# A change to a kernel

A Trainium2 kernel in Tile. Each change is traced through the code before it is run; then its result is given, and at the end why.

## The inputs

From the reference program:

~~~python
kernel_name = 'mk_cond_resid_d1_seqx_r2_324d77'
_drawn_inputs = setup_inputs
def setup_inputs(seed: int=0):
    np.random.seed(seed)
    _w = jnp.asarray
    def _rec_inputs():
        import jax
        import jax.numpy as jnp
        _rk = jax.random.key(seed)
        x = 7.22e-05 + 1 * jax.random.normal(jax.random.fold_in(_rk, 1), (16, 512, 1024), jnp.float32)
        _lenS = 512 - jax.random.randint(jax.random.fold_in(_rk, 7), (16,), 0, max(1, 512 // 4) + 1, jnp.int32)
        _lenS2 = 512 - jax.random.randint(jax.random.fold_in(_rk, 8), (16,), 0, max(1, 512 // 4) + 1, jnp.int32)
        cond_2048 = jax.random.bernoulli(jax.random.fold_in(_rk, 11), 0.5063, (16, 1024)).astype(jnp.float32)
        return (x, cond_2048)
    x, cond_2048 = _rec_inputs()
    def _L0_cond_setup():
        import jax, jax.numpy as jnp
        import numpy as np
        NH = 8
        NEG = -1e+30
        key = jax.random.key(seed)
        k1, k2, k3, k4 = jax.random.split(key, 4)
        B, D, T = (4, 512, 1024)
        x = jax.random.normal(k1, (B, D, T), dtype=jnp.float32)
        mask = jax.random.randint(k2, (B, T), 0, 2).astype(jnp.float32)
        lim = float(np.sqrt(6.0 / (D + D)))
        Wq = jax.random.uniform(k3, (D, D), dtype=jnp.float32, minval=-lim, maxval=lim)
        Wo = jax.random.uniform(k4, (D, D), dtype=jnp.float32, minval=-lim, maxval=lim)
        return {'x': x, 'mask': mask, 'Wq': Wq, 'Wo': Wo}
    _L0_cond_all = _L0_cond_setup()
    _L0_cond_in = {k: v for k, v in _L0_cond_all.items() if k in ('Wq', 'Wo')}
    del _L0_cond_all
    return {'x': x, 'cond_2048': cond_2048, 'L0_cond_Wq': _L0_cond_in['Wq'], 'L0_cond_Wo': _L0_cond_in['Wo']}
def setup_inputs(seed=0):
    import zlib
    import numpy as np
    out = dict(_drawn_inputs(seed))
    spreads = {}
    factors = {}
    for name, (base, spread) in spreads.items():
        noise = np.random.default_rng([zlib.crc32(name.encode()), seed]).standard_normal(out[name].shape)
        drawn = base * np.exp(spread * noise) if base else spread * noise
        out[name] = jnp.asarray(drawn.astype(out[name].dtype))
    for name, factor in factors.items():
        out[name] = (out[name] * factor).astype(out[name].dtype)
    return out
~~~

## The kernel

This version passes the check below. Parts that the changes do not touch are left out, as marked.

~~~python
from contextlib import ExitStack, contextmanager
import numpy as np
import concourse.bacc as bacc
import concourse.bass as bass
import concourse.tile as tile
from concourse import mybir
from concourse.bass_utils import run_bass_kernel_spmd
from concourse.masks import make_identity
F32 = mybir.dt.float32
F32R = mybir.dt.float32r
F16 = mybir.dt.float16
I32 = mybir.dt.int32
AF = mybir.ActivationFunctionType
ALU = mybir.AluOpType
AX = mybir.AxisListType
PS = bass.MemoryType.PSUM
P = 128
D = 512
T = 1024
H = 8
DK = 64
NP = H // 2
DC = D // P
TB = T // P
SCALE = 0.125
NEG = -1.0e30
C = 544
CT = C - 512
CX = 560
HG = H // 2
NB = TB + 1
NMIN = 384
MMAX = 18.0
LIFT = 15 * float(np.log(2.0))
MMIN = 2.0 ** -13
SX = 256.0
SW = 4096.0
XMAX = 32768.0
WMAX = 16384.0
HPO = 300
RATES = {"T": 1.0, "D": 0.55, "A": 0.3, "X": 0.3}
MOST = {"T": 2.0, "D": 1.3, "A": 1.1, "X": 1.0}
APART = 2.4
class Fast:
    def __init__(self, ctx, tc, x, x_nat, mask_t, wq_t, wo_t, out):
        self.tc, self.nc = tc, tc.nc
        self.x, self.x_nat, self.out = x, x_nat, out
        self.B = B = x.shape[0] // T
        self.wide = [C if b < 5 else 528 if b < B - 2 else 512 for b in range(B)]
        self.kept = [C if b < B - 2 else 512 for b in range(B)]
        pool = lambda name, bufs, **k: ctx.enter_context(tc.tile_pool(name=name, bufs=bufs, **k))
        self.const = pool("const", 1)
        self.one = pool("one", 1)
        self.dram = pool("dram", 8, space=bass.MemoryType.DRAM)
        self.ps_s = pool("ps_s", 1, space=PS)
        self.ps_m = pool("ps_m", 3, space=PS)
        self.S = self.ps_s.tile([P, 5 * 512], F32, tag="s", name="pss")
        self.st = {}
        self.last_pe = None
        self.scatters = []
        self.exp, self.pool = [], []
        self.paced, self.beat = False, None
        self.urgent, self.spare = [], []
        self.lines, self.credit = {k: [] for k in RATES}, {k: 0.0 for k in RATES}
        self.idle, self.now, self.many = 0.0, 0.0, 9
        self.w, self.raw = {}, {}
        self.src = {"q": wq_t, "o": wo_t}
        self.setup(mask_t)
    def sb(self, shape, dt, tag, bufs=1):
        return self.one.tile(shape, dt, tag=tag, bufs=bufs, name=tag)
    def pm(self, shape):
        return self.ps_m.tile(shape, F32, tag="m", name="pm")
    def then(self, i):
        if self.last_pe is not None:
            self.tc.add_manual_dep(i.ins, self.last_pe.name,
                                   mybir.DependencyInfo(mybir.DependencyClass.NoSync, mybir.DependencyReason.DATA),
                                   reason="products keep the order of the text")
        self.last_pe = self.pe = i.ins
        return i
    def mm(self, out, lhsT, rhs, start=True, stop=True):
        return self.then(self.nc.tensor.matmul(out, lhsT=lhsT, rhs=rhs, start=start, stop=stop))
    def tr(self, out, x, ident):
        return self.then(self.nc.tensor.transpose(out, x, ident))
    def setup(self, mask_t):
        nc, const = self.nc, self.const
        B = self.B
        fixed = self.fixed = lambda name, shape, dt=F32: const.tile(shape, dt, name=name)
# ... lines 88 to 95 left out
        def iota(name, shape, pattern, base=0, mult=0, dt=F32):
            t = fixed(name, shape, dt)
            nc.gpsimd.iota(t, pattern=pattern, base=base, channel_multiplier=mult,
                           allow_small_or_imprecise_dtypes=True)
            return t
# ... lines 101 to 103 left out
        self.io128 = iota("io128", [P, P], [[1, P]], 0, 0, F16)
        self.ident = fixed("ident", [P, P])
        make_identity(nc, self.ident)
        self.slot5 = iota("slot5", [P, 5], [[P, 5]], 0, 1)
        self.row = iota("row", [P, C - NMIN], [[1, C - NMIN]], NMIN, 0)
# ... lines 109 to 123 left out
    def setup2(self):
        nc, fixed = self.nc, self.fixed
        self.quad = fixed("quad", [P, HG])
        nc.vector.tensor_reduce(self.quad, self.ident.rearrange("p (r t) -> p r t", r=HG), AX.X, ALU.add)
        self.X = [fixed("X%d" % k, [P, 2 * DC, CX], F16) for k in range(2)]
        for x in self.X:
            nc.gpsimd.memset(x[:, :, C + 1:], 0.0)
        self.rcol = fixed("rcol", [P, P])
        self.smcol = fixed("smcol", [P, P])
        for t in (self.rcol, self.smcol):
            nc.gpsimd.memset(t, 0.0)
        self.id16 = fixed("id16", [P, P], F16)
        nc.vector.tensor_copy(self.id16, self.ident)
        self.big = fixed("big", [P, self.B + 2 * DC])
        self.half = fixed("half", [P, 2])
# ... lines 139 to 144 left out
        self.sel[16] = fixed("sel16", [P, 1, H])
        nc.vector.tensor_reduce(self.sel[16][:, 0], self.ident.rearrange("p (h t) -> p h t", h=H), AX.X, ALU.add)
        for n in (32, 16):
            self.hm[n] = fixed("hm%d" % n, [P, 2])
            nc.vector.tensor_reduce(self.hm[n], self.ident.rearrange("p (r k t) -> p k r t", k=2, t=n), AX.XY, ALU.add)
        self.rem = fixed("rem", [P, P])
        nc.gpsimd.iota(self.rem.rearrange("p (r t) -> p r t", t=32), pattern=[[0, HG], [1, 32]], base=512, channel_multiplier=0,
                       allow_small_or_imprecise_dtypes=True)
        nc.vector.tensor_tensor(self.rem, self.rem, self.ident, ALU.mult)
        self.tokt[32] = fixed("tokt32", [P, 1])
        nc.vector.tensor_reduce(self.tokt[32], self.rem, AX.X, ALU.add)
        self.tokt[16] = fixed("tokt16", [P, 1])
        nc.vector.scalar_tensor_tensor(self.tokt[16], self.hm[16][:, 1:2], -16.0, self.tokt[32], ALU.mult, ALU.add)
    def load(self, name, c, half=None, after=None):
        if name not in self.w:
            self.w[name] = tuple(self.fixed("w" + name + k, [P, DC, D], F16) for k in "hl")
        cols = slice(0, D) if half is None else slice(half * D // 2, (half + 1) * D // 2)
        raw = self.sb([P, D], F32, "xa", 16)[:, cols]
        self.once(self.nc.sync.dma_start(out=raw, in_=self.src[name][c * P:(c + 1) * P, cols]), after)
        self.raw[name, c, half] = raw, cols
    def split(self, name, c, half=None):
        self.drip(("s", name), 0.65, lambda: self.split_now(name, c, half), "A")
    def split_now(self, name, c, half):
        nc = self.nc
        raw, cols = self.raw[name, c, half]
        hi, lo = (w[:, c, cols] for w in self.w[name])
        with self.behind(*self.exp):
            nc.scalar.activation(hi, raw, AF.Copy, scale=SW)
        nc.vector.scalar_tensor_tensor(lo, raw, SW, hi, ALU.mult, ALU.subtract)
    def order(self):
        nc, B = self.nc, self.B - 2
# ... lines 176 to 195 left out
    def permute(self):
        nc, B = self.nc, self.B - 2
        at, mh = self.at16, self.later16
        each = self.sb([P, B, TB, B], F16, "ch")
        self.once(nc.vector.tensor_tensor(each, at.unsqueeze(2).broadcast_to([P, B, TB, B]),
                                mh.rearrange("p b j -> p j b").unsqueeze(1).broadcast_to([P, B, TB, B]), ALU.mult), self.beat)
        with nc.allow_low_precision(reason="one of the terms is 0 or 1, the others are 0"):
            nc.vector.tensor_reduce(self.later16, each, AX.X, ALU.add)
    def active(self, b0, b1):
        nc = self.nc
        if b0:
            mh = self.later16[:, b0 - 2:b1 - 2]
            self.act = mh, mh
            return
        B = b1 - b0
        mb = self.sb([P, B, TB], F32, "sc", 3)
        nc.vector.tensor_scalar(mb, self.mt[:, b0:b1], 0.5, None, ALU.is_gt)
        mh = self.sb([P, B, TB], F16, "mh")
        nc.vector.tensor_copy(mh, mb)
        self.act = mb, mh
    def slots(self, b0, b1):
        nc = self.nc
        B = b1 - b0
        NC = B * TB
# ... lines 220 to 223 left out
        self.mm(pr, lhsT=self.tri, rhs=mh, start=True, stop=False)
# ... lines 225 to 251 left out
        nc.vector.tensor_tensor(oh, hi.unsqueeze(2).broadcast_to([P, NC, NB]),
                                self.ionb.unsqueeze(1).broadcast_to([P, NC, NB]), ALU.is_equal)
        for b in range(B):
            nc.vector.tensor_tensor(self.oht[:, b0 + b], oh[:, b * TB:(b + 1) * TB, :],
                                    self.tok.unsqueeze(2).broadcast_to([P, TB, NB]), ALU.mult)
    def facts(self, b0, b1):
        self.facts_sums(b0, b1)
        self.facts_end(b0, b1)
    def facts_sums(self, b0, b1):
        nc = self.nc
        B = b1 - b0
# ... lines 263 to 277 left out
    def facts_end(self, b0, b1):
        nc = self.nc
        B = b1 - b0
        ok = self.ok[:, b0:b1]
        t = self.sb([P, B], F32, "sc", 3)
        pe = self.pm([P, B])
        self.mm(pe, lhsT=self.on16, rhs=self.whole_masks, start=True, stop=True)
        with self.hurry():
            nc.vector.tensor_scalar(t, pe, float(T), None, ALU.is_equal)
        nc.vector.tensor_tensor(ok, ok, t, ALU.mult)
    def hot(self, b):
        nc = self.nc
        self.drip(("h", b), 1.2, lambda: self.hot_now(b))
    def hot_now(self, b):
        nc = self.nc
        ol = self.st[b]["ol"] = self.sb([P, TB, P], F16, "tmp", 2)
        lo = self.lo[:, b]
        nc.vector.tensor_tensor(ol, self.io128.unsqueeze(1).broadcast_to([P, TB, P]),
                                lo.unsqueeze(2).broadcast_to([P, TB, P]), ALU.is_equal)
    def index(self, b):
        nc = self.nc
        self.need(("h", b))
        s = self.st[b]
        ol = s["ol"]
        pi = self.pm([P, NB])
        for j in range(TB):
            self.mm(pi, lhsT=ol[:, j, :], rhs=self.oht[:, b, j, :], start=(j == 0), stop=(j == TB - 1))
        s["idx"] = self.sb([P, NB], I32, "idx", 7)
        base = float(b * T) if b < 2 else self.base[:, b - 2:b - 1]
        i = s["at"] = nc.vector.tensor_scalar(s["idx"], pi, base, None, ALU.add).ins
        with self.behind(i):
            group = self.group[b]
            if b == group[-1] and self.kept[b] > 512:
                s["tails"] = self.sb([P, 1], I32, "tails", 3)
                for k, o in enumerate(group):
                    nc.vector.tensor_copy(s["tails"][k * CT:(k + 1) * CT], self.st[o]["idx"][:CT, 4:5])
            A = s["A"] = self.wide[b]
# ... lines 315 to 320 left out
    def behind(self, *ins):
        with ExitStack() as st:
            for i in ins:
                st.enter_context(self.tc.issue_after(i))
            yield
    def once(self, dma, after):
        if after is not None:
            self.tc.add_manual_dep(dma.ins, after.name,
                                   mybir.DependencyInfo(mybir.DependencyClass.Sync, mybir.DependencyReason.DATA),
                                   reason="other transfers come first")
    def warm(self, n):
        t = self.pm([P, P])
        for _ in range(n):
            self.mm(t, lhsT=self.on16, rhs=self.on16)
    def post(self, transfer, before=None, urgent=True):
        if self.paced:
            (self.urgent if urgent else self.spare).append([before, transfer])
        else:
            if before:
                before()
            transfer()
    def drip(self, key, cost, f, line="D", wait=0.0):
        if self.paced:
            self.lines[line].append((key, cost, f, self.now + wait))
        else:
            f()
    def pop(self, name, k=0):
        x = self.lines[name].pop(k)
        self.credit[name] -= x[1]
        x[2]()
    def need(self, key):
        for name, line in self.lines.items():
            while True:
                k = next((k for k, x in enumerate(line) if x[0] == key), None)
                if k is None:
                    break
                self.pop(name, k)
    def after(self, t):
        self.idle += t
        self.now += t
        self.issue()
        for name, line in self.lines.items():
            self.credit[name] = min(self.credit[name] + RATES[name] * t, MOST[name])
            while True:
                k = next((k for k, x in enumerate(line) if x[3] <= self.now), None)
                if k is None or line[k][1] > self.credit[name]:
                    break
                self.pop(name, k)
    def issue(self):
        line = self.urgent or self.spare
        if self.paced and self.idle < (APART if len(self.urgent) + len(self.spare) < self.many else APART / 2):
            return
        if line:
            self.idle = 0.0
            before, transfer = line.pop(0)
            if before:
                before()
            transfer()
        if self.spare and self.spare[0][0]:
            self.spare[0][0]()
            self.spare[0][0] = None
    def rows(self, idx, tile):
        n = idx.shape[0]
        with self.behind(*self.pool):
            dma = self.nc.gpsimd.indirect_dma_start(out=tile[:n], out_offset=None, in_=self.x,
                                                    in_offset=bass.IndirectOffsetOnAxis(ap=idx, axis=0))
        self.once(dma, self.beat)
        self.pool = [dma.ins]
        return tile
    def gather(self, b, j):
        self.post(lambda: self.gather_now(b, j))
    def gather_now(self, b, j):
        s = self.st[b]
        if j < 4:
            s["xa"].append(self.rows(s["idx"][:, j:j + 1], self.sb([P, D], F32, "xa", 16)))
        else:
            s["xt"] = self.rows(s["idx"][:s["A"] - 512, 4:5], self.sb([P, D], F32, "xt"))
    def start(self, b):
        s = self.st[b] = {"xa": [], "hl": [], "v": [], "c": [], "xm": [], "ps": {}, "edge": {}, "parts": []}
        s["ms2"] = self.sb([P, 2 * DC], F32, "ms2", 2)
    def load_half(self, b, k, after=None):
        c, h = k // 2, k % 2
        t = self.sb([P, T // 2], F32, *((("xm", 2), ("ub", 3), ("xi", 4), ("xi", 4))[k // 2 if b < 2 else 0]))
        self.once(self.nc.sync.dma_start(out=t, in_=self.x_nat[b, c * P:(c + 1) * P, h * T // 2:(h + 1) * T // 2]), after)
        self.st[b]["xm"].append(t)
    def sum_half(self, b, k):
        self.drip(("m", b), 1.0, lambda: self.sum_now(b, k), "A")
    def sum_now(self, b, k):
        s = self.st[b]
        with self.behind(*self.exp):
            self.nc.scalar.activation(s["xm"][k], s["xm"][k], AF.Copy, accum_out=s["ms2"][:, k:k + 1])
    def load_all(self, b, c, after=None):
        if c == 0:
            self.st[b]["row"] = self.nc.values_load(self.first_row[0:1, b - 2:b - 1], engines=[mybir.EngineType.SP], min_val=0,
                                                    max_val=self.B - 1, skip_runtime_bounds_check_because="a rank's batch is one of all")
        t = self.sb([P, T], F32, "xm", 2)
        src = self.x_nat[bass.ds(self.st[b]["row"], 1), c * P:(c + 1) * P, :].rearrange("o p t -> (o p) t")
        self.once(self.nc.sync.dma_start(out=t, in_=src), after)
        self.st[b]["xm"].append(t)
    def hurry(self):
        return self.tc.high_priority(offset=HPO)
    def xsplit(self, b, dst, src, scaled=False):
        nc = self.nc
        xh, xl = self.X[b % 2][:, :DC], self.X[b % 2][:, DC:]
        with self.hurry():
            if scaled:
                nc.vector.tensor_copy(xh[dst], src)
                nc.vector.tensor_tensor(xl[dst], src, xh[dst], ALU.subtract)
            else:
                nc.scalar.activation(xh[dst], src, AF.Copy, scale=SX)
                self.last_xs = nc.vector.scalar_tensor_tensor(xl[dst], src, SX, xh[dst], ALU.mult, ALU.subtract).ins
    def range_x(self, b, c):
        self.drip(("r", b), 0.65, lambda: self.range_now(b, c))
    def range_now(self, b, c):
        nc, s = self.nc, self.st[b]
        if c == 0:
            s["top4"] = self.sb([P, DC], F32, "top4", 2)
        self.once(nc.vector.tensor_reduce(s["top4"][:, c:c + 1], self.X[b % 2][:, c, :s["A"] + 1], AX.X, ALU.max, apply_absolute_value=True),
                  self.beat)
        if c == DC - 1:
            nc.vector.tensor_reduce(self.big[:, b:b + 1], s["top4"], AX.X, ALU.max)
    def range_w(self, name, c):
        self.drip(("w", name), 0.65, lambda: self.range_w_now(name, c))
    def range_w_now(self, name, c):
        k = self.B + DC * "qo".index(name) + c
        self.once(self.nc.vector.tensor_reduce(self.big[:, k:k + 1], self.w[name][0][:, c, :], AX.X, ALU.max, apply_absolute_value=True),
                  self.beat)
    def ranges(self):
        nc, B = self.nc, self.B
        ok = self.sb([P, B + 2 * DC], F16, "okr")
        nc.vector.tensor_scalar(ok[:, :B], self.big[:, :B], XMAX, None, ALU.is_le)
        nc.vector.tensor_scalar(ok[:, B:], self.big[:, B:], WMAX, None, ALU.is_le)
        pe = self.pm([P, B + 2 * DC])
        self.mm(pe, lhsT=self.on16, rhs=ok)
        least = self.sb([P, 1], F32, "okl")
        nc.vector.tensor_reduce(least, pe, AX.X, ALU.min)
        nc.vector.tensor_scalar(least, least, float(P), None, ALU.is_equal)
        nc.vector.tensor_scalar(self.ok, self.ok, least, None, ALU.mult)
    def xt(self, b, k):
        nc, s = self.nc, self.st[b]
        A = s["A"]
# ... lines 462 to 466 left out
        if n:
            x = s["xa"][k] if k < 4 else s["xt"]
            if b == 0:
                if k > 2:
# ... lines 471 to 480 left out
    def turn_x(self, b, k, n, x):
        nc, s = self.nc, self.st[b]
        hs = s["hs"][:n, k:k + 1]
        t = self.sb([P, 2, D], F16, "xs", 2)
        with self.behind(*self.exp):
            nc.scalar.activation(t[:n, 0], x[:n], AF.Copy, scale=hs)
        nc.vector.scalar_tensor_tensor(t[:n, 1], x[:n], hs, t[:n, 0], ALU.mult, ALU.subtract)
        nc.sync.dma_start(out=self.X[b % 2][:, :, k * P:k * P + n], in_=t[:n].rearrange("p k d -> p (k d)"), transpose=True)
    def mean_x(self, b):
        self.need(("m", b))
        nc, s = self.nc, self.st[b]
        A = s["A"]
# ... lines 493 to 501 left out
    def query(self, b, e, g):
        nc, s = self.nc, self.st[b]
        A = s["A"]
# ... lines 505 to 550 left out
    def value_sum(self, b, e):
        s = self.st[b]
        def add():
            self.once(self.nc.vector.tensor_tensor(s["v"][e], s["parts"][e][:, 0], s["parts"][e][:, 1], ALU.add), self.beat)
        def square_after():
            self.need(("va", b, e))
            with self.behind(*self.exp):
                self.squares(b, e)
        self.drip(("va", b, e), 0.65, add, "D", 5.5)
        self.drip(("v", b, e), 0.65, square_after, "A", 7.0)
    def squares(self, b, e):
        nc, s = self.nc, self.st[b]
        v = s["v"][e]
        sq = self.sb([P, 4 * P], F32, "tmp", 2)
        nc.scalar.activation(sq, v.rearrange("p k d -> p (k d)"), AF.Square)
        nc.vector.tensor_reduce(s["sd"][:, e, :], sq.rearrange("p (k d) -> p k d", d=DK), AX.X, ALU.add)
    def tails(self, b, es):
        nc, s = self.nc, self.st[b]
        A, n = s["A"], s["nt"]
# ... lines 570 to 579 left out
    def tail(self, b, e):
        nc, s = self.nc, self.st[b]
        A, n = s["A"], s["nt"]
        edge = s["edge"][e] = self.sb([P, 4, 2 * (C - 512)], F16, "edge", 5)[:, :, :2 * n].rearrange("p (h t) n -> p h t n", h=2)
        for h, at in enumerate((A - 2 * n, 0)):
            nc.vector.tensor_scalar(edge[:, h], s["hl"][e][:, :, at:at + 2 * n], self.half[:, h:h + 1], None, ALU.mult)
        nc.vector.tensor_tensor(s["tk"][:, e].rearrange("p t (h n) -> p t h n", h=2),
                                s["hl"][e][:, :, 512:512 + n].unsqueeze(2).broadcast_to([P, 2, 2, n]),
                                self.half.unsqueeze(1).unsqueeze(3).broadcast_to([P, 2, 2, n]), ALU.mult)
# ... lines 589 to 606 left out
    def peaks(self, b, es):
        nc, s = self.nc, self.st[b]
        for e in es:
            self.need(("v", b, e))
        g = slice(es[0], es[-1] + 1)
        sm = self.smcol[:, 2 * es[0]:2 * es[-1] + 2].rearrange("p (e h) -> p e h", h=2)
        nc.vector.tensor_reduce(sm, s["sd"][:, g, :].rearrange("p e (k h) -> p e h k", h=2), AX.X, ALU.max)
        if s["nt"]:
            nc.vector.tensor_tensor(sm, sm, s["sdt"][:, g], ALU.max)
    def top(self, b, es):
        nc, s = self.nc, self.st[b]
        pt = self.pm([P, P])
        self.tr(pt, self.smcol, self.ident)
        m = s["m"] = self.sb([P, 1], F32, "m", 2)
        with self.hurry():
            nc.vector.tensor_reduce(m, pt, AX.X, ALU.max)
# ... lines 623 to 627 left out
        self.mm(pb, lhsT=s["m"].broadcast_to([P, P]), rhs=self.ident[:, :H])
# ... lines 629 to 649 left out
    def padding(self, b, corr, nm):
        with self.behind(*self.exp):
            self.nc.scalar.activation(corr, nm, AF.Exp)
        self.nc.vector.tensor_scalar(corr, corr, self.npad[:, b:b + 1], None, ALU.mult)
    def pieces(self, off, A):
        cut = -(-off // 512) * 512
        if cut == off:
            cut += 512
        return [(0, min(A, cut - off))] + ([(cut - off, A)] if cut - off < A else [])
    def sums(self, b):
        s = self.st[b]
        if "z" not in s:
            s["z"] = self.sb([P, H, 4], F32, "z", 2)
            s["zt"] = self.sb([P, 2], F32, "zt", 2)
    def scores(self, b, p, half, between=None):
        nc, s = self.nc, self.st[b]
        A = s["A"]
# ... lines 667 to 698 left out
        A, n = s["A"], s["nt"]
# ... lines 700 to 723 left out
        A, n = s["A"], s["nt"]
# ... lines 725 to 736 left out
    def attend(self, b, p):
        nc, s = self.nc, self.st[b]
        A, nt = s["A"], s["nt"]
        CH = A // 2
        self.need(("va", b, p))
        self.need(("pt", b))
        c = self.sb([P, C], F32, "c", 5)
        for g in range(2):
            cols = slice(g * CH, (g + 1) * CH)
            po = self.pm([P, CH])
            for i in range(4):
                for k in range(2):
                    self.mm(po[k * DK:(k + 1) * DK], lhsT=s["v"][p][:, i, k * DK:(k + 1) * DK], rhs=s["ps"][p, i, k][:, cols],
                            start=(i == 0), stop=(i == 3 and not nt))
            if nt:
                n = min(6 * nt, P)
                self.mm(po, lhsT=s["vt"][:n, p], rhs=s["pt"][:n, p, cols], start=False, stop=(nt != CT))
                if nt == CT:
                    self.mm(po, lhsT=s["vt"][:DK, p], rhs=s["pu"][:, p, cols], start=False)
            with self.hurry():
                nc.scalar.copy(c[:, cols], po)
            self.after(2.0)
        s["c"].append(c)
    def recip_sums(self, b, es):
        nc, s = self.nc, self.st[b]
        self.need(("c", b))
        nt, corr = s["nt"], s["corr"]
        lo, hi = 2 * es[0], 2 * es[-1] + 2
        r = self.rcol[:, 4 * lo:4 * hi]
        m = r.rearrange("p (h k) -> p h k", k=4)
        with self.hurry():
            nc.vector.tensor_tensor(m, s["z"][:, lo:hi, :], corr[:, lo:hi].unsqueeze(2).broadcast_to([P, hi - lo, 4]), ALU.subtract)
            j = 0
            if nt and hi == H:
                j = 2 if nt == CT else 1
                nc.vector.tensor_tensor(self.rcol[:, 32:32 + j], s["zt"][:, :j], corr[:, H:H + j], ALU.subtract)
            q = self.rcol[:, 4 * lo:4 * hi + j]
            nc.vector.tensor_scalar(q, q, 1e-35, 1.0 / SX, ALU.max, ALU.mult)
            nc.vector.reciprocal(q, q)
            nc.vector.tensor_tensor(m, m, self.hit[:, b, :4].unsqueeze(1).broadcast_to([P, hi - lo, 4]), ALU.mult)
            if j:
                t = self.rcol[:, 32:32 + j]
                nc.vector.tensor_tensor(t, t, s["hitt"].broadcast_to([P, j]), ALU.mult)
    def recip_rows(self, b, es):
        nc, s = self.nc, self.st[b]
        A, nt = s["A"], s["nt"]
        pt = self.pm([P, P])
        self.tr(pt, self.rcol, self.ident)
        rr = self.sb([34, P], F32, "rr", 2)
        with self.hurry():
            nc.vector.tensor_copy(rr, pt[:34])
        rd = self.dram.tile([34, P], F32, tag="rd", name="rd")
        nc.sync.dma_start(out=rd, in_=rr)
        if es[0] == 0:
            s["rb"] = self.sb([P, NP, C], F32, "rb")
        rb = s["rb"]
        g = slice(es[0], es[-1] + 1)
        for k in range(2):
            rows = slice(k * DK, (k + 1) * DK)
            src = rd[:32, :].rearrange("(p k i) t -> k p (i t)", k=2, i=4)[k:k + 1, g]
            nc.sync.dma_start(out=rb[rows, g, :512], in_=src.broadcast_to([DK, len(es), 512]))
        for k in range(2 if nt else 0):
            rows = slice(k * DK, (k + 1) * DK)
            src = rd[32:34, :].rearrange("j t -> (j t)")[:H * nt].rearrange("(p k t) -> k p t", k=2, t=nt)[k:k + 1, g]
            nc.sync.dma_start(out=rb[rows, g, 512:A], in_=src.broadcast_to([DK, len(es), nt]))
    def norm(self, b, p):
        nc, s = self.nc, self.st[b]
        group = self.group[b]
        k = b - group[0]
        o = k * CT
        if p == 0:
            s["ch"] = self.sb([P, NP, 512], F16, "ch")
            s["cl"] = self.sb([P, NP, 512], F16, "cl")
            if self.kept[b] > 512:
                if k == 0:
                    s["ct"] = self.sb([P, NP, P], F16, "cth"), self.sb([P, NP, P], F16, "ctl")
                else:
                    s["ct"] = self.st[b - 1]["ct"]
                th, tl = s["ct"]
                k += len(group) * CT
                nc.vector.tensor_copy(th[:, :, k], s["mq"])
                nc.vector.tensor_tensor(tl[:, :, k], s["mq"], th[:, :, k], ALU.subtract)
        self.drip(("n", b, p), 0.9, lambda: self.norm_scale(b, p))
        self.drip(("n", b, p), 1.1, lambda: self.norm_split(b, p, o))
    def norm_scale(self, b, p):
        nc, s = self.nc, self.st[b]
        A = s["A"]
        c = s["c"][p]
        if A < self.kept[b]:
            nc.vector.tensor_copy(c[:, A:], s["mq"][:, p:p + 1].broadcast_to([P, C - A]))
        self.once(nc.vector.tensor_tensor(c[:, :A], c[:, :A], s["rb"][:, p, :A], ALU.mult), self.beat)
        nc.vector.scalar_tensor_tensor(c[:, NMIN:A], s["nh"], s["mq"][:, p:p + 1], c[:, NMIN:A], ALU.mult, ALU.add)
    def norm_split(self, b, p, o):
        nc, s = self.nc, self.st[b]
        c = s["c"][p]
        ch, cl = s["ch"][:, p, :], s["cl"][:, p, :]
        self.once(nc.vector.tensor_copy(ch, c[:, :512]), self.beat)
        nc.vector.tensor_tensor(cl, c[:, :512], ch, ALU.subtract)
        if self.kept[b] > 512:
            th, tl = (t[:, p, o:o + CT] for t in s["ct"])
            nc.vector.tensor_copy(th, c[:, 512:])
            nc.vector.tensor_tensor(tl, c[:, 512:], th, ALU.subtract)
    def product(self, ch, cl, cols, po=None, es=range(DC)):
        if po is None:
            po = self.pm([P, D])
        self.need(("s", "o"))
        wh, wl = self.w["o"]
        for e in es:
            for k, (a, w) in enumerate(((ch, wh), (ch, wl), (cl, wh))):
                self.beat = self.mm(po[:cols.stop - cols.start], lhsT=a[:, e, cols], rhs=w[:, e, :],
                                    start=(e == 0 and k == 0), stop=(e == DC - 1 and k == 2)).ins
        return po
    def plus(self, x, po):
        self.nc.vector.scalar_tensor_tensor(x, po, 1.0 / (SX * SW), x, ALU.mult, ALU.add)
    def project(self, b, i, *part):
        s = self.st[b]
        for p in range(NP):
            self.need(("n", b, p))
        po = self.product(s["ch"], s["cl"], slice(i * P, (i + 1) * P), *part)
        x = s["xa"][i]
        with self.hurry():
            self.plus(x, po)
        self.after(2.6)
        self.scatter(s["idx"][:, i:i + 1], x)
    def late(self, b, j, tag="xi", bufs=4):
        s = self.st[b]
        self.post(lambda: self.late_now(s, b, j, *(("xg", 1) if j == 4 else (tag, bufs))), urgent=j == 4)
    def late_now(self, s, b, j, tag, bufs):
        idx = s["tails"][:len(self.group[b]) * CT] if j == 4 else s["idx"][:P if j < 8 else T - self.kept[b] - 3 * P, j:j + 1]
        s.setdefault("xi", {})[j] = self.rows(idx, self.sb([P, D], F32, tag, bufs)), idx
    def project_tail(self, b, *part):
        nc, s = self.nc, self.st[b]
# ... lines 869 to 875 left out
        with self.hurry():
            nc.scalar.activation(us[n:m], po[n:m], AF.Copy, scale=1.0 / (SX * SW))
            self.spread(group, [us[k:k + 1, :] for k in range(n, m)])
            x, idx = s["xi"][4]
            self.plus(x[:n], po[:n])
        self.scatter(idx, x[:n])
    def project_means(self, b):
        nc = self.nc
        group = self.group[b]
        n = len(group)
        m = self.sb([P, 2, NP, n], F16, "um")
        for k, o in enumerate(group):
            mq = self.st[o]["mq"]
            nc.vector.tensor_copy(m[:, 0, :, k], mq)
# ... lines 890 to 894 left out
    def spread(self, group, rows):
        nc = self.nc
        ud = self.dram.tile([len(group), D], F32, tag="ud", name="ud")
        for k, row in enumerate(rows):
            nc.sync.dma_start(out=ud[k:k + 1, :], in_=row)
        for k, o in enumerate(group):
            ub = self.st[o]["ub"] = self.sb([P, D], F32, "ub", 3)
            nc.sync.dma_start(out=ub, in_=ud[k:k + 1, :].broadcast_to([P, D]))
    def rest(self, b, j):
        s = self.st[b]
        def add():
            x, idx = s["xi"][j]
            n = idx.shape[0]
            self.once(self.nc.vector.tensor_tensor(x[:n], x[:n], s["ub"][:n], ALU.add), self.beat)
        def leave():
            x, idx = s["xi"][j]
            self.scatter_now(idx, x[:idx.shape[0]])
        self.post(leave, add, False)
    def scatter(self, idx, x):
        self.post(lambda: self.scatter_now(idx, x))
    def scatter_now(self, idx, x):
        with self.behind(*(() if self.pool and self.pool[0] in self.scatters else self.pool)):
            dma = self.nc.gpsimd.indirect_dma_start(out=self.out, out_offset=bass.IndirectOffsetOnAxis(ap=idx, axis=0),
                                                    in_=x, in_offset=None)
        self.once(dma, self.beat)
        i = dma.ins
        self.tc.declare_no_dep(i, group="scatter", reason="the slots of all batches are different rows")
        self.tc.add_to_no_dep_group("scatter", i)
        self.scatters.append(i)
        self.pool = [i]
    def last(self, b):
        s = self.st[b]
        for p in range(3):
            self.need(("n", b, p))
        self.recip_sums(b, [3])
        self.attend(b, 3)
        self.recip_rows(b, [3])
        self.paced = False
        while self.urgent or self.spare:
            self.issue()
        pos = [self.S[:, i * 512:(i + 1) * 512] for i in range(4)]
        for i in range(4):
            self.product(s["ch"], s["cl"], slice(i * P, (i + 1) * P), pos[i], range(3))
        self.norm(b, 3)
        for i in range(4):
            self.project(b, i, pos[i], range(3, DC))
    def run(self, flag):
        B = self.B
        ALL, LOW, HIGH = [0, 1, 2, 3], [0, 1], [2, 3]
        self.group = {}
        ends = list(range(B - 3, -1, -3))[::-1] + [B - 1]
        tails, rests = {}, {}
        for i, e in enumerate(ends):
            g = list(range(ends[i - 1] + 1 if i else 0, e + 1))
            for k, b in enumerate(g):
                self.group[b] = g
                rests.setdefault(min(e + 1 + (k if e < B - 3 else k // 2), B - 1), []).append(b)
            tails[e + 1] = e
        groups = [(2, 4), (4, 8), (8, 11), (11, B - 2), (B - 2, B)]
# ... lines 954 to 1010 left out
        sums(4)
        first_top = self.st[0]["top"]
        self.value(0, 2)
        self.query(0, 3, 1)
        self.xt(1, 1)
        sums(6)
        self.value(0, 3)
        self.tails(0, HIGH)
        self.tail_value(0, HIGH)
        for c in range(DC):
            self.load("o", c, None, first_top)
        self.paced = True
        L = lambda f, *a: lambda: f(*a)
        Q = lambda n, e, g: L(self.query, n, e, g)
        for b in range(B + 1):
            o, n, a = b - 1, b + 1, b + 2
            if b == B:
                self.last(o)
                break
            if b == B - 2:
                self.many = 0
            fill = [[] for _ in range(8)]
            side = [[] for _ in range(8)]
            if b:
                fill[0] += [L(self.recip_rows, o, ALL), L(self.attend, o, 3)]
                for p in range(NP):
                    side[p + 1].append(L(self.norm, o, p))
            else:
                fill[0] += [L(self.peaks, 0, HIGH), L(self.top, 0, HIGH), Q(1, 0, 0)]
                fill[1] += [L(self.bottom, 0, HIGH), Q(1, 0, 1), L(self.tail_scores, 0)]
                side[0] += [L(self.xt, 1, k) for k in range(2, 5)] + [L(self.range_x, 0, c) for c in range(DC)]
            for g in groups:
                if b == g[0] - 2:
                    if not b:
                        side[0] += [L(self.permute)]
                    fill[0 if b else 1] += [L(self.active, *g), L(self.slots, *g)]
                if b == g[0] - 1:
                    fill[1] += [L(self.facts_sums, *g)]
                    fill[3] += [L(self.facts_end, *g)]
            if b:
                fill[0] += [L(self.tail_scores, b)]
            for p in range(3):
                fill[2 * p + 2].insert(0, L(self.attend, b, p))
            after = [[], []]
            if n < B:
                if b in tails:
                    fill[0] += [L(self.late, o, 4)]
                    fill[5] += [L(self.project_tail, o)]
                for k, x in enumerate(rests.get(b, [])):
                    fill[6 * k] += [L(self.late, x, j) for j in range(5, 9)]
                    after[k] += [L(self.rest, x, j) for j in range(5, 9)]
                V = lambda e: L(self.value, n, e)
                if b:
                    fill[0 if b > 1 else 1] += [Q(n, 0, 0)]
                    fill[1] += [Q(n, 0, 1), V(0), Q(n, 1, 0), Q(n, 1, 1), V(1)]
                    fill[3] += [Q(n, 2, 0), Q(n, 2, 1), V(2), Q(n, 3, 0)]
                    fill[4] += [Q(n, 3, 1), V(3)]
                    for c in range(DC):
                        side[c // 2].append(L(self.range_x, n, c))
                else:
                    fill[2] += [V(0), Q(n, 1, 0)]
                    fill[3] += [Q(n, 1, 1), V(1), Q(n, 2, 0)]
                    fill[4] += [Q(n, 2, 1), V(2)]
                    fill[5] += [Q(n, 3, 0), Q(n, 3, 1), V(3)]
                    for c in range(DC):
                        side[3 + c].append(L(self.range_x, n, c))
                if b:
                    side[3].insert(1, L(self.tails, n, LOW))
                    side[4].insert(1, L(self.tails, n, [2]))
                    side[5].insert(0, L(self.tails, n, [3]))
                else:
                    side[6] += [L(self.tails, n, ALL)]
                fill[5 if b else 6] += [L(self.tail_value, n, ALL)]
                fill[6] += [L(self.peaks, n, ALL)]
                if b:
                    fill[7] += [L(self.top, n, ALL), L(self.bottom, n, ALL)]
                else:
                    fill[7] += [L(self.top, n, ALL)]
            if a < B:
                self.start(a)
                for c in range(DC):
                    fill[2 * c // 2].append(L(self.load_all, a, c, None if b else first_top))
                    side[c + 2 if b else 4 + c // 2].append(L(self.sum_half, a, c))
                if not b or any(b == g[0] - 2 for g in groups):
                    fill[0 if b else 1] += [L(self.hot, a)]
                else:
                    side[0] += [L(self.hot, a)]
                fill[1 if b else 3] += [L(self.index, a)] + [L(self.gather, a, j) for j in range(5 if self.wide[a] > 512 else 4)]
                for k, st in enumerate((4, 5, 6, 6, 7)):
                    side[st].append(L(self.xt, a, k))
            for c in range(DC):
                if b == 1:
                    side[c].append(L(self.split, "o", c))
                if b in (2, 3):
                    side[2 * c].append(L(self.range_w, "qo"[b - 2], c))
            if b:
                P_ = [L(self.project, o, i) for i in range(4)]
                fill[5] = P_[:2] + fill[5]
                fill[7] = [P_[2]] + fill[7][:1] + [P_[3]] + fill[7][1:]
            fill[6] += after[0]
            fill[7] += after[1]
            if b == B - 1:
                fill[0] += [L(self.project_means, b)]
                fill[7] += [self.ranges]
                places = [("xi", 4), ("xa", 16)]
                come = [[L(self.late, x, j, *places[k % 2]) for j in range(5, 9)] for k, x in enumerate(rests[b])]
                leave = [[L(self.rest, x, j) for j in range(5, 9)] for x in rests[b]]
                fill[0] += come[0]
                for k, (c, l) in enumerate(zip(come[1:] + [[]], leave)):
                    fill[3 + k] += c + l
                fill[6] = [fill[6][0], L(self.recip_sums, b, [0, 1, 2]), L(self.recip_rows, b, [0, 1, 2])] + fill[6][1:]
                side[7] += [L(self.norm, b, p) for p in range(3)]
            if b:
                self.recip_sums(o, ALL)
            for st in range(8):
                self.scores(b, st // 2, st % 2, L(self.bottom, 1, ALL) if b == 1 and st == 0 else None)
                self.issue()
                for f in side[st]:
                    f()
                for f in fill[st]:
                    f()
                    self.issue()
            self.st.pop(b - 4, None)
        bad = self.const.tile([1, 1], F32, name="bad")
        self.nc.vector.tensor_reduce(bad, self.ok[0:1, :], AX.X, ALU.add)
        self.nc.vector.tensor_scalar(flag, bad, -1.0, float(B), ALU.mult, ALU.add)
def general_batch(tc, pools, consts, b, x, mask, out):
    nc = tc.nc
    big, wrk, small, ps_s, ps_t, ps_o = pools
    ident, wq, wo = consts
    bs = bass.ds(b, 1)
    xt = big.tile([P, TB, D], F32, name="g_xt")
    nc.sync.dma_start(out=xt, in_=x[bs].rearrange("o (j p) d -> p (o j) d", p=P))
    cm = big.tile([P, T], F32, name="g_cm")
    nc.scalar.dma_start(out=cm, in_=mask[bs].broadcast_to([P, T]))
    rm = small.tile([P, TB], F32, name="g_rm")
    with nc.allow_non_contiguous_dma(reason="mask by token"):
        nc.scalar.dma_start(out=rm, in_=mask[bs].rearrange("o (j p) -> p (o j)", p=P))
    neg = big.tile([P, T], F32, name="g_neg")
    nc.vector.tensor_scalar(neg, cm, -1.0, -NEG, ALU.add, ALU.mult)
    xT = big.tile([P, DC, T], F32, name="g_xT")
    for c in range(DC):
        for g in range(2):
            pt = ps_t.tile([P, 4, P], F32, name="g_pt")
            for k in range(4):
                nc.tensor.transpose(pt[:, k, :], xt[:, 4 * g + k, c * P:(c + 1) * P], ident)
            nc.vector.tensor_copy(xT[:, c, g * 512:(g + 1) * 512], pt.rearrange("p k t -> p (k t)"))
    qT = big.tile([P, DC, T], F32, name="g_qT")
    for e in range(DC):
        for g in range(2):
            pq = ps_o.tile([P, 512], F32, name="g_po")
# ... lines 1162 to 1165 left out
    v = big.tile([P, TB, D], F32, name="g_v")
    for j in range(TB):
        pt = ps_t.tile([P, 4, P], F32, name="g_pt")
        for e in range(DC):
            nc.tensor.transpose(pt[:, e, :], qT[:, e, j * P:(j + 1) * P], ident)
        nc.vector.tensor_copy(v[:, j, :], pt.rearrange("p k t -> p (k t)"))
    for i in range(TB):
        ctx = wrk.tile([P, D], F32, name="g_ctx")
        for h in range(H):
            r0, e = (h % 2) * DK, h // 2
            ps = ps_s.tile([P, T], F32, name="g_ps")
            for g in range(2):
                nc.tensor.matmul(ps[:, g * 512:(g + 1) * 512], lhsT=qT[r0:r0 + DK, e, i * P:(i + 1) * P],
                                 rhs=qT[r0:r0 + DK, e, g * 512:(g + 1) * 512], start=True, stop=True)
            lg = wrk.tile([P, T], F32, name="g_lg")
            nc.vector.scalar_tensor_tensor(lg, ps, SCALE, cm, ALU.mult, ALU.mult)
            nc.vector.tensor_tensor(lg, lg, neg, ALU.add)
            nc.vector.tensor_scalar(lg, lg, rm[:, i:i + 1], None, ALU.mult)
            mx = small.tile([P, 1], F32, name="g_mx")
            nc.vector.tensor_reduce(mx, lg, AX.X, ALU.max)
            nmx = small.tile([P, 1], F32, name="g_nmx")
            nc.vector.tensor_scalar(nmx, mx, -1.0, None, ALU.mult)
            z = small.tile([P, 1], F32, name="g_z")
            p = wrk.tile([P, T], F32, name="g_p")
            nc.scalar.activation(p, lg, AF.Exp, bias=nmx, scale=1.0, accum_out=z)
            rz = small.tile([P, 1], F32, name="g_rz")
            nc.vector.reciprocal(rz, z)
            pT = wrk.tile([P, TB, P], F32, name="g_pT")
            for g in range(2):
                pt = ps_t.tile([P, 4, P], F32, name="g_pt")
                for k in range(4):
                    nc.tensor.transpose(pt[:, k, :], p[:, (4 * g + k) * P:(4 * g + k + 1) * P], ident)
                nc.scalar.copy(pT[:, 4 * g:4 * g + 4, :], pt)
            pc = ps_o.tile([P, DK], F32, name="g_pc")
            for j in range(TB):
                nc.tensor.matmul(pc, lhsT=pT[:, j, :], rhs=v[:, j, h * DK:(h + 1) * DK],
                                 start=(j == 0), stop=(j == TB - 1))
            nc.vector.tensor_scalar(ctx[:, h * DK:(h + 1) * DK], pc, rz, None, ALU.mult)
        cT = wrk.tile([P, 4, P], F32, name="g_cT")
        pt = ps_t.tile([P, 4, P], F32, name="g_pt")
        for e in range(DC):
            nc.tensor.transpose(pt[:, e, :], ctx[:, e * P:(e + 1) * P], ident)
        nc.scalar.copy(cT, pt)
        po = ps_o.tile([P, 512], F32, name="g_po")
        for e in range(DC):
            nc.tensor.matmul(po, lhsT=cT[:, e, :], rhs=wo[:, e, :], start=(e == 0), stop=(e == DC - 1))
        ot = wrk.tile([P, D], F32, name="g_ot")
        nc.vector.tensor_tensor(ot, po, xt[:, i, :], ALU.add)
        nc.sync.dma_start(out=out[bs, i * P:(i + 1) * P, :].rearrange("o p d -> (o p) d"), in_=ot)
def general(tc, x, mask, wq_t, wo_t, out, B):
# ... lines 1216 to 1218 left out
    with ExitStack() as c:
        pool = lambda name, bufs, **k: c.enter_context(tc.tile_pool(name=name, bufs=bufs, **k))
# ... lines 1221 to 1223 left out
        ident = k.tile([P, P], F32, name="g_ident")
        make_identity(nc, ident)
        wq = k.tile([P, DC, D], F32, name="g_wq")
        nc.sync.dma_start(out=wq, in_=wq_t.rearrange("(c p) e -> p c e", p=P))
        wo = k.tile([P, DC, D], F32, name="g_wo")
# ... lines 1229 to 1231 left out
def attention_kernel(tc, x, x_nat, mask_t, mask, wq_t, wo_t, out):
    nc = tc.nc
    B = x.shape[0] // T
    with tc.tile_pool(name="flag", bufs=1) as fp:
        flag = fp.tile([1, 1], I32, name="flag")
# ... lines 1237 to 1240 left out
        with tc.If(bad > 0):
            first = nc.vector.memset(flag, 0)
            for i in fast.scatters:
                tc.add_manual_dep(first.ins, i.name, mybir.DependencyInfo(mybir.DependencyClass.Sync, mybir.DependencyReason.DATA),
                                  reason="the rows are written again")
            general(tc, x, mask, wq_t, wo_t, out, B)
def arrays_of(x, cond_2048, L0_cond_Wq, L0_cond_Wo):
    B = x.shape[0]
    return {
        "x_in": np.ascontiguousarray(np.transpose(x, (0, 2, 1))).reshape(B * T, D),
        "x_nat_in": np.ascontiguousarray(x),
        "mask_t_in": np.ascontiguousarray(np.transpose(cond_2048.reshape(B, TB, P), (2, 0, 1))),
        "mask_in": np.ascontiguousarray(cond_2048),
        "wq_in": np.ascontiguousarray(np.transpose(L0_cond_Wq)),
        "wo_in": np.ascontiguousarray(np.transpose(L0_cond_Wo)),
    }
def kernel(x, cond_2048, L0_cond_Wq, L0_cond_Wo):
    nc = bacc.Bacc("TRN2", target_bir_lowering=False, num_devices=1, dynamic_dma_scratch_size=4096)
    arrays = arrays_of(x, cond_2048, L0_cond_Wq, L0_cond_Wo)
    aps = [nc.dram_tensor(n, a.shape, mybir.dt.from_np(a.dtype), kind="ExternalInput").ap() for n, a in arrays.items()]
    out = nc.dram_tensor("y_out", arrays["x_in"].shape, F32, kind="ExternalOutput").ap()
    with tile.TileContext(nc) as tc:
        attention_kernel(tc, *aps, out)
    r = run_bass_kernel_spmd(nc, [arrays], core_ids=[0])
    B, d, t = x.shape
    return np.ascontiguousarray(np.transpose(r.results[0]["y_out"].reshape(B, t, d), (0, 2, 1)))
~~~

## The check

Each version is built for the chip and then run in the instruction-level simulator with its race detector on. The run must end, and the outputs must be finite and agree with the reference within bounds. A version can fail by a data race, a semaphore race, a deadlock, NaN or inf, wrong values, a read of memory that it has not written, or a refusal by the build. The simulator fills memory that was never written with NaN and refuses most reads of bytes that still belong to an earlier tile. Tile gives a tile its slot at its first write; tiles of one tag take their slots in the order in which the code first writes them, while other ready work may be reordered; a deadlock over slots is found when the kernel is built. The race detector takes semaphore waits and drains, with what follows from them, as order. Queue order serves between TensorE's matmuls and transposes, except in the row-tile case below; on another engine it does not order a compute instruction's write after an earlier compute instruction's read, whatever the distance. It also counts as data races, when nothing orders them, two engines on one PSUM bank and 32-partition quadrant, reads included; two matmuls from different row tiles of one tiling mode into one bank and quadrant; and two Pool instructions in which different Q7 cores both read or both write the same 16 partitions, the cores being counted from each operand's start partition. A wait on an engine's compute instruction covers its earlier compute instructions. Most reads of SBUF or PSUM bytes last written under another tensor's name are refused, padding included.

## Change 1, to the kernel above

~~~diff
--- before.py
+++ after.py
@@ -61,7 +61,7 @@
         self.exp, self.pool = [], []
         self.paced, self.beat = False, None
         self.urgent, self.spare = [], []
-        self.lines, self.credit = {k: [] for k in RATES}, {k: 0.0 for k in RATES}
+        self.lines, self.credit, self.rates = {k: [] for k in RATES}, {k: 0.0 for k in RATES}, dict(RATES)
         self.idle, self.now, self.many = 0.0, 0.0, 9
         self.w, self.raw = {}, {}
         self.src = {"q": wq_t, "o": wo_t}
@@ -360,7 +360,7 @@
         self.now += t
         self.issue()
         for name, line in self.lines.items():
-            self.credit[name] = min(self.credit[name] + RATES[name] * t, MOST[name])
+            self.credit[name] = min(self.credit[name] + self.rates[name] * t, MOST[name])
             while True:
                 k = next((k for k, x in enumerate(line) if x[3] <= self.now), None)
                 if k is None or line[k][1] > self.credit[name]:
@@ -824,7 +824,7 @@
         c = s["c"][p]
         if A < self.kept[b]:
             nc.vector.tensor_copy(c[:, A:], s["mq"][:, p:p + 1].broadcast_to([P, C - A]))
-        self.once(nc.vector.tensor_tensor(c[:, :A], c[:, :A], s["rb"][:, p, :A], ALU.mult), self.beat)
+        self.once(nc.vector.tensor_tensor(c[:, :A], c[:, :A], s["rb3"] if "rb3" in s else s["rb"][:, p, :A], ALU.mult), self.beat)
         nc.vector.scalar_tensor_tensor(c[:, NMIN:A], s["nh"], s["mq"][:, p:p + 1], c[:, NMIN:A], ALU.mult, ALU.add)
     def norm_split(self, b, p, o):
         nc, s = self.nc, self.st[b]
@@ -928,7 +928,12 @@
             self.need(("n", b, p))
         self.recip_sums(b, [3])
         self.attend(b, 3)
-        self.recip_rows(b, [3])
+        r = self.pm([P, 512])
+        for i in range(4):
+            for k in range(2):
+                c = 4 * (2 * 3 + k) + i
+                self.mm(r[k * DK:(k + 1) * DK, i * P:(i + 1) * P], lhsT=self.rcol[:, c:c + 1].broadcast_to([P, DK]), rhs=self.ident)
+        s["rb3"] = r
         self.paced = False
         while self.urgent or self.spare:
             self.issue()
@@ -1029,12 +1034,14 @@
                 break
             if b == B - 2:
                 self.many = 0
+            if b == B - 1:
+                self.rates["D"] = 1.0
             fill = [[] for _ in range(8)]
             side = [[] for _ in range(8)]
             if b:
                 fill[0] += [L(self.recip_rows, o, ALL), L(self.attend, o, 3)]
                 for p in range(NP):
-                    side[p + 1].append(L(self.norm, o, p))
+                    side[p + 1 if b < B - 1 else 1].append(L(self.norm, o, p))
             else:
                 fill[0] += [L(self.peaks, 0, HIGH), L(self.top, 0, HIGH), Q(1, 0, 0)]
                 fill[1] += [L(self.bottom, 0, HIGH), Q(1, 0, 1), L(self.tail_scores, 0)]
@@ -1052,12 +1059,14 @@
             for p in range(3):
                 fill[2 * p + 2].insert(0, L(self.attend, b, p))
             after = [[], []]
+            free = [("xm", 2)] * 2 + [("xs", 2)] * 2
             if n < B:
                 if b in tails:
                     fill[0] += [L(self.late, o, 4)]
                     fill[5] += [L(self.project_tail, o)]
                 for k, x in enumerate(rests.get(b, [])):
-                    fill[6 * k] += [L(self.late, x, j) for j in range(5, 9)]
+                    places = [("xi", 4)] * 4, free
+                    fill[6 * k] += [L(self.late, x, j, *places[k][j - 5]) for j in range(5, 9)]
                     after[k] += [L(self.rest, x, j) for j in range(5, 9)]
                 V = lambda e: L(self.value, n, e)
                 if b:
@@ -1103,17 +1112,20 @@
                     side[c].append(L(self.split, "o", c))
                 if b in (2, 3):
                     side[2 * c].append(L(self.range_w, "qo"[b - 2], c))
-            if b:
+            if b == B - 1:
+                for i in range(4):
+                    fill[(3, 5, 5, 6)[i]].append(L(self.project, o, i))
+            elif b:
                 P_ = [L(self.project, o, i) for i in range(4)]
                 fill[5] = P_[:2] + fill[5]
                 fill[7] = [P_[2]] + fill[7][:1] + [P_[3]] + fill[7][1:]
             fill[6] += after[0]
             fill[7] += after[1]
             if b == B - 1:
-                fill[0] += [L(self.project_means, b)]
+                fill[1] += [L(self.project_means, b)]
                 fill[7] += [self.ranges]
-                places = [("xi", 4), ("xa", 16)]
-                come = [[L(self.late, x, j, *places[k % 2]) for j in range(5, 9)] for k, x in enumerate(rests[b])]
+                places = [("xi", 4)] * 4, [("xa", 16)] * 4, free
+                come = [[L(self.late, x, j, *places[k][j - 5]) for j in range(5, 9)] for k, x in enumerate(rests[b])]
                 leave = [[L(self.rest, x, j) for j in range(5, 9)] for x in rests[b]]
                 fill[0] += come[0]
                 for k, (c, l) in enumerate(zip(come[1:] + [[]], leave)):
~~~

### Trace

1. The hunks, in order.
 - `__init__`: adds `self.rates`, a copy of RATES.
 - `after`: credits now use `self.rates`.
 - `norm_scale`: the multiplier is `s["rb3"]` if present, otherwise `s["rb"][:, p, :A]`.
 - `last`: `recip_rows(b, [3])` is replaced by eight fp32 matmuls into one `pm` tile [128, 512] (tag "m", one bank).
 - `run`: the D rate becomes 1.0 at b = B-1, and all four norms of o go to side[1] there.
 - `late` tiles of the second rest of a batch go to tags "xm" and "xs".
 - Projects of o move to fill 3, 5, 5, 6 at B-1, `project_means` moves to fill[1], and the places per rest are relisted.

2. Constants. B = 16, and the ends are 1, 4, 7, 10, 13, 15. Groups are [0,1], [2..4], [5..7], [8..10], [11..13], [14,15]. Rests: batches below 14 have at most one each; rests[14] = [11,12] and rests[15] = [13,14,15]. Both `wide` and `kept` are 512 for 14 and 15, so their A is the 512 set from `wide`.

3. Are the values in `r` the ones that the removed DMA delivered? The old path took row 8p+4k+i of the transposed rcol; for p = 3 that is 24+4k+i. The new column is `4 * (2 * 3 + k) + i`, the same number. The matmul gives out[m, n] = sum over partitions of rcol[q, c]·ident[q, n] = rcol[n, c], for every m of 64. First trip i=0, k=0: column 24 to rows 0..63, columns 0..127. Middle trip i=2, k=0: column 26 to columns 256..383. Last i=3, k=1: column 31 to rows 64..127, columns 384..511. All 128×512 elements are written. The layout agrees.

4. Can a zero product spoil it? A non-finite entry times 0 gives NaN. `recip_sums` clamps with ALU.max at 1e-35 and multiplies by 1/256; the reciprocal is at most 2.56e37, below the fp32 limit. The old transpose also ran rcol through the PE. Finite.

5. Written bits. Each matmul uses start=True over its own columns and quadrants. The Trainium skill's PSUM page says that `first_mm` clears bits and not data, and nothing accumulates here, so earlier pieces survive. The two halves are column tiles 0 and 64 with full K = 128, the same row span, so no row-tile collision arises. The output is 2 KiB, one bank.

6. Operand legality. lhsT is an fp32 [128,1] slice broadcast to 64 columns and rhs is fp32 ident. `bottom` already feeds `s["m"].broadcast_to([P, P])` as a stationary operand with an ident slice. `norm_scale` then reads c in SBUF and r in PSUM on VectorE; one tensor input from PSUM is within the limit, and both are [128, 512].

7. Who might take the bank of `r` while it is live? ps_m has three slots. Between the eight matmuls and `norm(b, 3)` come the drained transfers, which allocate SBUF only, and `self.product(..., pos[i], range(3))`, where po is given, so no `pm`. With paced False, `norm` runs scale and split at once. The later projects also use pos. S holds five banks and ps_m three, eight in all. No slot cycle.

8. Could a norm of p < 3 pick up rb3? `last` opens with `self.need(("n", b, p))` for p 0..2, which pops both parts of each before `s["rb3"] = r`. Those parts read rb pieces written by `recip_rows(b, [0, 1, 2])`. The piece p = 3 of rb now stays unwritten; is it read? Only norm(15, 3) would, and it takes rb3. Closed.

9. Rate and norms at b = 15. side[1] runs after fill[0], so `recip_rows(14, ALL)` and `attend(14, 3)` have been emitted and `s["c"]` has four entries. Tag "c" has five slots: four of 14 plus attend(15,0) in fill[2]. attend(15,1) in fill[4] needs the first one back; project(14,0) in fill[3] forces every norm of 14 out through `need`. That holds.

10. Tags "ch" and "cl", one slot each. Tiles of 14 are first written after project(13,3), emitted in fill[7] of trip 14. Tiles of 15 come from side[7], and project(14,3) is in fill[6]. The reader is emitted before the next writer. The single "rb": the list becomes attend(15,2), recip_sums, recip_rows, project(14,3). The new rb is requested after project(14,0) flushed all norms of 14. No stale reader remains. `fill[6][0]` is still the attend, since project was appended.

11. `ranges` has no need() for the "r" entries; does the reordering delay range_x(15)? Those are queued in sides 0 and 1 of trip 14 and `after` takes the first eligible entry, ahead of later norms; the D rate rises only. Forced norm pops lower credit, but the printed line puts the ranges almost a whole trip earlier. Some `after` calls lie in left-out lines; nothing printed shows a starvation.

12. Tags "xm" and "xs" as gather targets. Sizes: [128,512] fp32 is 2048 bytes; xs slots are 2·512·2 = 2048 bytes and xm slots 4096. Indices j-5 run 0..3 over four entries, and bufs agree at 2. Other users: load_all's last batch is 15, in fills 0..3 of trip 13, its sums queued by side[5] of 13; turn_x of 15 is queued from sides 4..6 of 13. late(12) is posted in fill[6] of 14. The writes of load and turn thus precede in text, and Tile orders the gather behind their readers. mean_x's callers are left out.

13. Second use of these slots: late(15) in fill[4] of trip 15. The spare list is first in, first out: late(12), rest(11), rest(12), late(13), late(14), rest(13), late(15), rest(14), rest(15). So the scatters of 12 that free xm and xs are emitted before late(15). xi for 13 follows rest(11) equally. late(14) in xa follows batch 12's scatters. The Pool chain goes forward only.

14. `ub` has three slots. project_means takes those of 11 and 12; their adds may be emitted later than fill[1]. Is there a cycle? Those adds wait on gathers and on `self.beat`, a product, and no product reads ub. Moving it from fill[0] to fill[1] only postpones the request. rest(14) starts in fill[4], after ub exists. idx has seven slots and st[14], st[15] are not popped. Part of project_means is left out.

15. Weighing. Nothing found is certain or likely to fail. The riskiest new access is VectorE's read of `r` in `norm_scale` for batch 15; it is closed by `s["rb3"] = r` after eight matmuls that cover the bank, with no other `pm` request before the read. Residual doubt sits in slot order for ub, xm and xs around left-out lines. The forecast is that the version would pass.

Verdict before the run: it passes the check (chance of passing: 86 in 100).

### Result

The version passed the check.

## Why change 1 passed

A near version read memory that it had not written, or went out of bounds:

~~~text
RuntimeError: Attempt to read data for sbuf tensor ch_13594 (id: 1777) accessed memory that's potentially conflicting with
  - ch_12995 (line 70, 
~~~

From that version to this one:

~~~diff
--- before.py
+++ after.py
@@ -1042,5 +1042,5 @@
                 fill[0] += [L(self.recip_rows, o, ALL), L(self.attend, o, 3)]
                 for p in range(NP):
-                    side[p + 1].append(L(self.norm, o, p))
+                    side[p + 1 if b < B - 1 else 1].append(L(self.norm, o, p))
             else:
                 fill[0] += [L(self.peaks, 0, HIGH), L(self.top, 0, HIGH), Q(1, 0, 0)]
~~~

The easiest place to break is the last paced trip, b = B-1 = 15. There project(14, 0) moves up to `fill[3]`, and each project reads all four p of `s["ch"]` and `s["cl"]` through `product`. Its guard, `self.need(("n", b, p))`, pops only entries already in a line; if `norm` has not run, nothing matches and it returns silently. That rule comes from the code.

The near version kept `side[p + 1]`, so norm(14, 3) sat in `side[4]`. The loop runs `side[st]` and then `fill[st]` per step, so `fill[3]` comes before `side[4]`. `norm` with p = 0 had already created `ch`, but column p = 3 had no writer when project(14, 0) read `a[:, e, cols]` at e = 3. Tag "ch" has one slot, so those bytes still belonged to an earlier tile. The message says this: `ch_13594` read over `ch_12995`, likely the tiles of batches 14 and 13 (the message does not name the batches).

`side[p + 1 if b < B - 1 else 1]` queues all four norms in `side[1]`, before `fill[3]`, so `need` finds and emits every split. Earlier trips keep `side[p + 1]`: their first project is in `fill[5]`, after `side[4]`. The near version on a chip was not run; by the code its product would use stale bytes.

The trace in hindsight. The forecast was right. Step 9 decided it, with `side[1]` ahead of `fill[3]` and `need` flushing every norm of 14, but it used this for the "c" slots. It never said that `need` passes silently over a norm not yet queued, and step 10 checked "ch" only for the next writer, not for a missing first write; so the main risk was closed only in part. The simulator pass settles the doubts about slot order for "ub", "xm" and "xs" and about starvation of range_x in this build. Step 11 rested partly on left-out `after` calls, step 12 on left-out `xt` and `mean_x`, step 14 on left-out `project_means`.

To carry over. When a consumer moves earlier in a hand-built schedule and is guarded by a "flush if queued" call such as `need`, check that every producer's enqueue comes before it in the emitted order, for the last index as well as the first, since the guard is silent when the entry is absent.
